# A change to a kernel

A Trainium2 kernel in raw Bass for eight cores. Each change is traced through the code before it is run; then its result is given, and at the end why.

## The inputs

From the reference program:

~~~python
kernel_name = 'mk_seq_preln_d1_jaxref_1024_ce47e1'
~~~

The reference program's inputs, by name, type and shape, before any split over the cores:

~~~text
L0_attn_x: float32 [16, 2048, 1024]
L0_attn_Wq: float32 [1024, 1024]
L0_attn_Wk: float32 [1024, 1024]
L0_attn_Wv: float32 [1024, 1024]
L0_attn_Wf1: float32 [1024, 128]
L0_attn_Wf2: float32 [128, 1024]
L0_attn_Wbeta: float32 [1024, 8]
L0_attn_Wog1: float32 [1024, 128]
L0_attn_Wog2: float32 [128, 1024]
L0_attn_norm_w: float32 [1024]
L0_attn_Wo: float32 [1024, 1024]
L0_ffn_w1: float32 [1024, 4096]
L0_ffn_b1: float32 [4096]
L0_ffn_w2: float32 [4096, 1024]
L0_ffn_b2: float32 [1024]
~~~

## The kernel

This version passes the check below. Parts that the changes do not touch are left out, as marked.

~~~python
import numpy as np
import ml_dtypes
from contextlib import ExitStack
import concourse.bass as bass
import concourse.mybir as mybir
from concourse.bass_utils import run_bass_kernel_spmd
F32 = mybir.dt.float32
BF16 = mybir.dt.bfloat16
AF = mybir.ActivationFunctionType
ALU = mybir.AluOpType
BF = ml_dtypes.bfloat16
AX = mybir.AxisListType.X
BATCH, NCORES, SEQ, D, H, HD = 16, 8, 2048, 1024, 8, 128
C, MACRO, FFN = 64, 256, 4096
# ... lines 15 to 20 left out
U = 32
# ... lines 22 to 26 left out
def build_program():
# ... lines 28 to 34 left out
    for nm, shp in (("w1", [D, FFN]), ("w2", [FFN, D])):
        wbf[nm] = nc.dram_tensor(f"wbf_{nm}", shp, BF16, kind="Internal")
# ... lines 37 to 56 left out
    with ExitStack() as ctx:
        def sb(cx, name, shape, dt=F32):
            return cx.enter_context(nc.sbuf_tensor(name, shape, dt))
        def sem(name):
            return ctx.enter_context(nc.semaphore(name))
        PS = [ctx.enter_context(nc.psum_tensor(f"PB{i}", [128, 512], F32)) for i in range(8)]
# ... lines 63 to 66 left out
        bank_full = [sem(f"bank_full{i}") for i in range(8)]
        bank_read = [sem(f"bank_read{i}") for i in range(8)]
        RING_D, RING_C = (0, 1, 2), (3, 4, 5, 6, 7)
        USE, fills, turns = {}, [0] * 8, {}
        def next_bank(ring, *key):
            turn = turns.get(ring, 0)
            turns[ring] = turn + 1
            b = ring[turn % len(ring)]
            fills[b] += 1
            USE[key] = (b, fills[b])
            return b, fills[b]
        def valid(m):
            return 0 <= m < NMA
        d_const, d_small, d_x = sem("d_const"), sem("d_small"), sem("d_x")
        d_wa, d_wb, d_nw = sem("d_wa"), sem("d_wb"), sem("d_nw")
        d_wq0, d_wk0, d_wv0 = sem("d_wq0"), sem("d_wk0"), sem("d_wv0")
        d_wqs, d_wks, d_wos = sem("d_wqs"), sem("d_wks"), sem("d_wos")
        d_stage = [sem("d_stage0"), sem("d_stage1")]
        d_wvs, d_ffn, d_vh = sem("d_wvs"), sem("d_ffn"), sem("d_vh")
# ... lines 86 to 98 stand in the diff
            Wf1 = sb(ca, "Wf1_bf", [128, 8 * HD], BF16)
            Wf2 = sb(ca, "Wf2_bf", [128, D], BF16)
# ... lines 101 to 103 left out
            mask = sb(ca, "mask", [128, C], BF16)
            rowsum = sb(ca, "rowsum", [128, 255], BF16)
            rowpick = sb(ca, "rowpick", [128, 8], BF16)
            keep = sb(ca, "keep", [128, 8 * (C + 1)], BF16)
# ... lines 108 to 113 stand in the diff
            lncol = sb(ca, "lncol", [128, 32])
            q = sb(ca, "q", [128, 2048], BF16)
            k = sb(ca, "k", [128, 2048], BF16)
            v = [sb(ca, f"v{i}", [128, 2048], BF16) for i in range(2)]
            y = sb(ca, "y", [128, 2048], BF16)
            foh = [sb(ca, f"foh{i}", [128, 512], BF16) for i in range(2)]
            lam = sb(ca, "lam", [128, U * (C + 1)])
            NE = 2
            E = [sb(ca, f"E{i}", [128, 8 * (C + 1)]) for i in range(NE)]
            Bt = [sb(ca, f"Bt{i}", [128, U * 128], BF16) for i in range(2)]
            Kt = sb(ca, "Kt", [128, U * 128], BF16)
            qd = [sb(ca, f"qd{i}", [128, U * C], BF16) for i in range(2)]
            Mx = sb(ca, "Mx", [128, 2048])
            Aq = sb(ca, "Aq", [128, U * C], BF16)
            Ktm = sb(ca, "Ktm", [128, U * 128], BF16)
            TT = sb(ca, "TT", [128, U * 128], BF16)
# ... lines 130 to 137 left out
            R = sb(ca, "R", [128, 16 * 128], BF16)
            W = sb(ca, "W", [128, 16 * 128], BF16)
# ... lines 140 to 147 left out
            Mb = Mx[:].bitcast(BF16)
# ... lines 149 to 151 left out
            def un(t, w):
                return t.rearrange("p (u w) -> p u w", w=w)
            M3, TT3, Tn3 = un(Mb, 128), un(TT[:], 128), un(Tn[:], 96)
# ... lines 155 to 158 left out
            S3b = un(S0b[:], 128)
            def two_steps(t, lo, n):
                a = t[:]
                return bass.AP(a.tensor, a.offset + lo, [list(a.ap[0]), [C + 1, 8], [1, n], [1, 2]])
# ... lines 163 to 169 stand in the diff
                    for j in range(4):
                        u = 4 * i + j
                        t = e.matmul(PS[b][:, j * 128:(j + 1) * 128], Bt[n % 2][:, u * 128:(u + 1) * 128],
# ... lines 173 to 189 left out
            def pe_gate(e, m):
                ob, on = USE["fo", m]
# ... lines 192 to 226 left out
            def pe_ss(e, d):
                b, n = next_bank(RING_D, "ss", d)
                e.wait_ge(bank_read[b], n - 1)
                e.wait_ge(a_sq, 4 * (d + 1))
                for s in range(2):
                    for h in range(8):
                        t = e.matmul(PS[b][:, s * 8 + h:s * 8 + h + 1],
                                     y[:, h * 256 + s * 128:h * 256 + (s + 1) * 128],
                                     onescol[:], start=True, stop=True)
                t.then_inc(bank_full[b], 1)
            def pe_fo(e, d):
                b, n = next_bank(RING_D, "fo", d)
                e.wait_ge(bank_read[b], n - 1)
                if d == 0:
                    e.wait_ge(d_small, 16 * 5)
                for i, Wt in enumerate((Wf1, Wog1)):
                    for kk in range(8):
                        t = e.matmul(PS[b][:, i * 256:(i + 1) * 256], Wt[:, kk * HD:(kk + 1) * HD],
                                     lnT[:, kk * MACRO:(kk + 1) * MACRO], start=(kk == 0), stop=(kk == 7))
                t.then_inc(bank_full[b], 1)
            def pe_v(e, d, i):
# ... lines 248 to 260 left out
            def pe_be(e, d):
                b, n = next_bank(RING_D, "be", d)
                e.wait_ge(bank_read[b], n - 1)
                for s in range(2):
                    for kk in range(8):
                        t = e.matmul(PS[b][:, s * 8:(s + 1) * 8],
                                     lnT[:, kk * MACRO + s * 128:kk * MACRO + (s + 1) * 128],
                                     Wbe[:, kk * H:(kk + 1) * H], start=(kk == 0), stop=(kk == 7))
                t.then_inc(bank_full[b], 1)
            def pe_f2(e, d, hp):
                if hp == 0:
                    ob, on = USE["fo", d]
# ... lines 273 to 280 left out
            def pe_steps(e, d):
                b, n = next_bank(RING_D, "cs", d)
                e.wait_ge(bank_read[b], n - 1)
                e.wait_ge(v_c, 3 * (d + 1))
                for c in range(2):
                    t = e.matmul(PS[b][:, c * 16:(c + 1) * 16], tosteps[:, c * 128:(c + 1) * 128],
                                 ceb[:, 16:32], start=True, stop=True)
                t.then_inc(bank_full[b], 1)
            def pe_merge(e, m, nm, hp):
                b, n = next_bank(RING_C, nm, m, hp)
                e.wait_ge(bank_read[b], n - 1)
                if nm == "Z1":
# ... lines 293 to 299 stand in the diff
                    if hp == 0:
                        e.wait_ge(v_sp, 2 * m + 2)
                        e.wait_ge(a_sp, 2 * m + 1)
                elif nm == "Z2":
                    ub, un_ = USE["U1", m, hp]
                    e.wait_ge(bank_read[ub], un_)
                    if hp == 0:
                        e.wait_ge(a_sp, 2 * m + 2)
                else:
                    zb, zn = USE["Z2", m, hp]
                    e.wait_ge(bank_read[zb], zn)
                    e.wait_ge(v_t21, 4 * m + hp + 1)
                for i in range(8):
                    u = 8 * hp + i
                    o = slice(i * 64, (i + 1) * 64)
                    if nm == "Z1":
# ... lines 316 to 323 stand in the diff
                t.then_inc(bank_full[b], 1)
            def pe_R(e, m, c):
                for g in range(4):
                    b, n = next_bank(RING_C, "R", m, c, g)
                    e.wait_ge(bank_read[b], n - 1)
                    if m or c:
                        e.wait_ge(g_s0b if g % 2 else a_s0b, 2 * (2 * m + c - 1) + g // 2 + 1)
# ... lines 331 to 389 left out
            def pe_lt(e, m):
                e.wait_ge(v_xn, 2 * (m + 1))
                for g in range(2):
# ... lines 393 to 395 left out
                    for i in range(8):
                        kk, s = 4 * g + i // 2, i % 2
                        t = e.transpose(psb(b)[:, i * 128:(i + 1) * 128],
                                        xn[:, s * D + kk * 128:s * D + (kk + 1) * 128], IDB)
                    t.then_inc(bank_full[b], 1)
            def pe_rs(e, m):
                b, n = next_bank(RING_D, "rs", m)
                e.wait_ge(bank_read[b], n - 1)
                for h in range(8):
                    e.wait_ge(a_ysq, 4 * m + h // 2 + 1)
                    t = e.matmul(PS[b][:, 0:MACRO], rowsum[:, 127 - h:255 - h],
                                 R[:, h * MACRO:(h + 1) * MACRO], start=(h == 0), stop=(h == 7))
                t.then_inc(bank_full[b], 1)
            def pe_out(e, m):
                e.wait_ge(v_hl, 2 * (m + 1))
# ... lines 411 to 432 left out
            def pe_a(e):
# ... lines 434 to 436 left out
                for it in range(-2, NMA):
# ... lines 438 to 502 stand in the diff
                    for half in range(2):
                        c0 = s * D + half * 512
                        e.bn_stats(lncol[:, 12 * s + 6 * half:12 * s + 6 * half + 6],
# ... lines 506 to 525 left out
            def dve_M(e, n):
                sb_, sn = USE["cs", n]
                e.wait_ge(bank_read[sb_], sn)
                for i in range(8):
                    b, f = USE["M", n, i]
                    e.wait_ge(bank_full[b], f)
                    if n:
                        zb, zn = USE["Z2", n - 1, i // 2]
                        e.wait_ge(bank_full[zb], zn)
                    u = 4 * i
# ... lines 536 to 541 stand in the diff
                if n:
                    ob, on = USE["O", n - 1, 1, 1]
                    e.wait_ge(bank_full[ob], on)
                mb = mask[:].unsqueeze(1).broadcast_to((128, 8, C))
                e.tensor_tensor(un(Aq[:, hp * 512:(hp + 1) * 512], C), un(PS[b][:], C), mb,
                                ALU.mult).then_inc(bank_read[b], 1)
# ... lines 548 to 560 left out
            def elim(e, n, lo, hi):
# ... lines 562 to 598 left out
            def dve_scan(e, d, hp):
                sl = slice(hp * 8 * (C + 1), (hp + 1) * 8 * (C + 1))
                e.wait_ge(a_lam, 8 * d + 2 * hp + 2)
                e.tensor_tensor_scan(lam[:, sl], keep[:], lam[:, sl], 0.0, ALU.mult,
                                     ALU.add).then_inc(v_scan, 1)
            def dve_ss(e, d):
                b, n = USE["ss", d]
                e.wait_ge(bank_full[b], n)
                if d:
                    e.wait_ge(a_rv, 2 * d)
                    e.wait_ge(v_c, 3 * d)
                e.tensor_copy(ssc[:], PS[b][:, 0:16]).then_inc(bank_read[b], 1)
            def dve_c(e, d):
# ... lines 612 to 618 left out
                e.scalar_tensor_tensor(ceb[:, 16:32], ssc[:], EPS_K, ceb[:, 0:16],
                                       ALU.add, ALU.mult).then_inc(v_ss, 1)
                e.wait_ge(v_ss, d + 1)
                e.reciprocal(ceb[:, 16:32], ceb[:, 16:32]).then_inc(v_c, 1)
                e.wait_ge(v_c, 3 * d + 2)
                e.tensor_scalar(ceb[:, 16:32], ceb[:, 16:32], -2.0, None, ALU.mult).then_inc(v_c, 1)
            def dve_steps(e, d):
                b, n = USE["cs", d]
                p = 32 * (d % 3)
# ... lines 628 to 635 stand in the diff
                    e.wait_ge(bank_full[b], n)
                    e.tensor_copy(TT3[0:32, us, 32:64], p3[0:32, :, 0:32])
                    e.tensor_copy(TT3[64:96, us, 96:128], p3[64:96, :, 32:64]).then_inc(bank_read[b], 1)
                    e.wait_ge(bank_read[b], n)
                    e.transpose(Tn3[32:64, us, 0:32], TT3[0:32, us, 32:64]).then_inc(v_t21, 1)
            def dve_R(e, m, c):
# ... lines 642 to 653 left out
            def dve_SO(e, m, c):
                for g in range(4):
# ... lines 656 to 659 left out
                    ss = S0f[:, g * 512:(g + 1) * 512]
                    e.tensor_tensor(ss, PS[b][:], ss, ALU.add).then_inc(bank_read[b], 1)
                    if g % 2:
                        half = g // 2
                        b, n = USE["O", m, c, half]
                        e.wait_ge(bank_full[b], n)
                        if c == 0 and half == 0:
                            gb, gn = USE["gt", m, 3]
                            e.wait_ge(bank_read[gb], gn)
                            if m:
                                ob, on = USE["wo", m - 1, 3]
                                e.wait_ge(bank_full[ob], on)
                            if valid(m + 2):
                                sb_, sn = USE["ss", m + 2]
                                e.wait_ge(bank_full[sb_], sn)
                        ya = y[:].rearrange("p (a c t) -> p a c t", c=2, t=C)[:, 8 * half:8 * half + 8, c, :]
                        ga = gate[:].rearrange("p (a c t) -> p a c t", c=2, t=C)[:, 8 * half:8 * half + 8, c, :]
                        e.scalar_tensor_tensor(ya, ga, 1.0, un(PS[b][:], C), ALU.add,
                                               ALU.mult).then_inc(bank_read[b], 1)
            def dve_hl(e, m):
                e.wait_ge(a_rms, 2 * (m + 1))
# ... lines 681 to 694 left out
            def dve_wo(e):
# ... lines 696 to 708 left out
                e.memset(TT[:], 0.0).then_inc(v_set, 1)
# ... lines 710 to 715 stand in the diff
                dve_norm(e, 0)
                dve_lt(e, 0)
                for it in range(-2, NMA):
                    m, n, d = it, it + 1, it + 2
# ... lines 720 to 769 stand in the diff
                        dve_wo(e)
            def act_ln(e, m):
                e.wait_ge(v_ln, 6 * (m + 1))
                e.activation(lncol[:, 28:30], lncol[:, 25:29:2], AF.Ln, bias=epsc[:, 0:1]).then_inc(a_ln, 1)
                e.wait_ge(a_ln, 2 * m + 1)
                if m:
                    e.wait_ge(v_xn, 2 * m)
                e.activation(lncol[:, 30:32], lncol[:, 28:30], AF.Exp, scale=-0.5).then_inc(a_ln, 1)
            def act_Kt(e, n, hp):
                b, f = USE["Kt", n, hp]
                e.wait_ge(bank_full[b], f)
                if n:
                    sb_, sn = USE["S", n - 1, 1, 3]
# ... lines 783 to 786 left out
            def act_gate(e, m):
                for hp in range(4):
                    b, n = USE["gt", m, hp]
                    e.wait_ge(bank_full[b], n)
                    if m:
                        ob, on = USE["O", m - 1, 1, hp // 2]
                        e.wait_ge(bank_read[ob], on)
                    e.activation(gate[:, hp * 512:(hp + 1) * 512], PS[b][:], AF.Tanh,
                                 scale=0.5).then_inc(bank_read[b], 1)
            def act_q(e, d, hp):
# ... lines 797 to 809 stand in the diff
                if d and hp == 0:
                    sb_, sn = USE["ss", d - 1]
                    e.wait_ge(bank_full[sb_], sn)
                    if d >= 3:
                        ob, on = USE["wo", d - 3, 3]
                        e.wait_ge(bank_full[ob], on)
                e.activation(y[:, hp * 512:(hp + 1) * 512], ks, AF.Square).then_inc(a_sq, 1)
            def act_fo(e, d):
                b, n = USE["fo", d]
                e.wait_ge(bank_full[b], n)
                if d >= 2:
                    gb, gn = USE["gt", d - 2, 3]
                    e.wait_ge(bank_full[gb], gn)
                e.copy(foh[d % 2][:], PS[b][:]).then_inc(bank_read[b], 1)
            def act_v(e, d):
                for i in range(4):
                    b, n = USE["v", d, i]
                    e.wait_ge(bank_full[b], n)
                    if d >= 2 and i == 0:
                        e.wait_ge(d_vh, 64 * (d - 1))
                    e.activation(v[d % 2][:, i * 512:(i + 1) * 512], PS[b][:], AF.Silu).then_inc(bank_read[b], 1)
            def act_be(e, d):
                b, n = USE["be", d]
                e.wait_ge(bank_full[b], n)
                if d:
                    e.wait_ge(v_c, 3 * d)
                e.activation(ceb[:, 0:16], PS[b][:, 0:16], AF.Exp, scale=-1.0).then_inc(bank_read[b], 1)
            def act_f2(e, d, hp):
                b, n = USE["f2", d, hp]
                e.wait_ge(bank_full[b], n)
                if d == 0 and hp == 0:
                    e.wait_ge(g_set, 1)
                l3 = lam3[:, 8 * hp:8 * hp + 8, 1:C + 1]
                e.activation(l3, un(PS[b][:], C), AF.Exp, scale=-1.0).then_inc(bank_read[b], 1)
                e.wait_ge(bank_read[b], n)
                e.activation(l3, l3, AF.Ln, bias=epsc[:, 3:4]).then_inc(a_lam, 2)
            def act_rv(e, d):
                p = 16 * (d % 2)
                b, n = USE["ss", d]
                e.wait_ge(bank_read[b], n)
                if d >= 2:
                    e.wait_ge(g_v, 2 * (d - 1))
# ... lines 852 to 864 stand in the diff
                e.wait_ge(v_scan, 4 * (d + 1))
                p = 32 * (d % 3)
                if d >= 3:
# ... lines 868 to 873 stand in the diff
                    if n:
                        b, f = USE["U2", n - 1, 3]
                        e.wait_ge(bank_full[b], f)
                    else:
                        e.wait_ge(g_set, 5)
                    dst, src, blocks = Tn3, cN3, (1, 2)
                else:
# ... lines 881 to 885 left out
                    dst, src, blocks = TT3, cT3, (2, 0)
# ... lines 887 to 890 left out
            def act_merge(e, m, nm, hp):
# ... lines 892 to 946 left out
            def act_out(e, m, i):
# ... lines 948 to 955 left out
                e.copy(po[:, (i % 2) * 512:(i % 2 + 1) * 512], PS[b][:]).then_inc(bank_read[b], 1)
            def act_a(e):
                e.wait_ge(v_set, 1)
                act_ln(e, 0)
                for it in range(-2, NMA):
# ... lines 961 to 1064 stand in the diff
                def dc(g):
                    return dcol[:, p + 8 * g + c:p + 8 * g + 8:2].unsqueeze(2).broadcast_to((128, 4, 128))
                for g in (1, 3):
                    b, n = USE["S", m, c, g]
                    e.wait_ge(bank_read[b], n)
                    ob, on = USE["O", m, c, g // 2]
                    e.wait_ge(bank_full[ob], on)
                    e.tensor_tensor(S3b[:, 4 * g:4 * g + 4, :], S3[:, 4 * g:4 * g + 4, :], dc(g),
                                    ALU.mult).then_inc(g_s0b, 1)
                for g in range(4):
                    if g % 2 == 0:
                        e.wait_ge(a_s0b, 2 * (2 * m + c) + g // 2 + 1)
                    else:
                        e.wait_ge(g_s0b, 2 * (2 * m + c) + g // 2 + 1)
                    s3 = S3[:, 4 * g:4 * g + 4, :]
                    e.tensor_tensor(s3, s3, dc(g), ALU.mult).then_inc(g_dec, 1)
# ... lines 1081 to 1086 stand in the diff
                        e.wait_ge(bank_read[b], n)
                    v3 = un(v[d % 2][:, s * D:(s + 1) * D], 128)
                    e.tensor_tensor(v3, v3, rv[:, p + 8 * s:p + 8 * s + 8].unsqueeze(2).broadcast_to((128, 8, 128)),
                                    ALU.mult).then_inc(g_v, 1)
            def pool_lane_init(e, n):
                if n:
                    e.wait_ge(v_tr, 2 * n)
# ... lines 1094 to 1109 stand in the diff
                                wh[nm].ap().rearrange("(k p) j -> p k j", p=128)
                                ).then_inc(d_wq0 if nm == "Wq" else d_wk0, 16)
                for dst, nm, w in ((Wf1, "Wf1", HD), (Wog1, "Wog1", HD), (Wbe, "Wbeta", H)):
                    e.dma_start(dst[:].rearrange("p (k j) -> p k j", k=8),
                                wh[nm].ap().rearrange("(k p) j -> p k j", p=128)).then_inc(d_small, 16)
                for dst, nm in ((Wf2, "Wf2"), (Wog2, "Wog2")):
                    e.dma_start(dst[:], wh[nm].ap()).then_inc(d_small, 16)
# ... lines 1117 to 1125 left out
                for it in range(-2, NMA):
                    m, n, d = it, it + 1, it + 2
                    vm, vn, vd = valid(m), valid(n), valid(d)
                    if it in (2, 5):
                        nm = "w1" if it == 2 else "w2"
# ... lines 1131 to 1147 stand in the diff
                if m:
                    e.wait_ge(v_xn, 2 * m)
                e.dma_start(xs[:].rearrange("p (s d) -> p s d", s=2),
                            x_h.ap()[:, m * TOK:(m + 1) * TOK, :].rearrange("s t d -> t s d")).then_inc(d_x, 16)
            def sp_vh(e, n):
                e.wait_ge(g_v, 2 * (n + 1))
                if n:
                    b, f = USE["W", n - 1, 1, 3]
                    e.wait_ge(bank_full[b], f)
                else:
                    e.wait_ge(g_set, 5)
                for s in range(2):
                    for c in range(2):
                        e.dma_start(Vh[1::2, (2 * s + c) * 1024:(2 * s + c + 1) * 1024],
                                    v[n % 2][c * C:(c + 1) * C, s * D:(s + 1) * D]).then_inc(d_vh, 16)
            def sync_a(e):
                sp_x(e, 0)
                for dst, src in ((ident, c_ident), (mask, c_mask), (rowsum, c_rowsum),
                                 (rowpick, c_rowpick), (keep, c_keep), (tosteps, c_tosteps)):
                    e.dma_start(dst[:], src.ap()).then_inc(d_const, 16)
# ... lines 1168 to 1191 left out
                for it in range(-1, NMA):
                    m, n, d = it, it + 1, it + 2
                    vm, vn, vd = valid(m), valid(n), valid(d)
# ... lines 1195 to 1198 left out
                    if vm and vd:
                        b, f = USE["k", d, 3]
                        e.wait_ge(bank_full[b], f)
                        if it == 0:
                            e.wait_ge(d_wks, 16)
                            e.wait_ge(d_wos, 32)
                        e.dma_start(WB[:], wbf["Wo"].ap()).then_inc(d_wb, 16)
                    if valid(d + 1):
                        b, f = USE["v", d, 3]
                        e.wait_ge(bank_full[b], f)
                        e.dma_start(WA[:], wbf["Wq"].ap()).then_inc(d_wa, 16)
                    if vn:
                        sp_vh(e, n)
                    if valid(it + 4):
                        sp_x(e, it + 4)
                    if vm:
                        for i in range(4):
                            s, j = i // 2, i % 2
                            b, f = USE["wo", m, i]
# ... lines 1218 to 1456 left out
~~~

## The check

Each version is built for the chip and then run in the instruction-level simulator with its race detector on. The run must end, and the outputs must be finite and agree with the reference within bounds. A version can fail by a data race, a semaphore race, a deadlock, NaN or inf, wrong values, a read of memory that it has not written, or a refusal by the build. The simulator fills memory that was never written with NaN and refuses most reads of bytes that still belong to an earlier tile.

## Change 1, to the kernel above

~~~diff
--- before.py
+++ after.py
@@ -86,13 +86,12 @@
         d_x2 = [sem("d_x2a"), sem("d_x2b")]
         a_ln, a_sq, a_lam, a_e, a_dc, a_rv = (sem(n) for n in (
             "a_ln", "a_sq", "a_lam", "a_e", "a_dc", "a_rv"))
-        a_s0b, a_ysq, a_rms, a_sp = (sem(n) for n in ("a_s0b", "a_ysq", "a_rms", "a_sp"))
+        a_s0b, a_ysq, a_rms, a_sp, a_z = (sem(n) for n in ("a_s0b", "a_ysq", "a_rms", "a_sp", "a_z"))
         v_set, v_wo, v_ln, v_xn, v_cmp, v_lm, v_el = (sem(n) for n in (
             "v_set", "v_wo", "v_ln", "v_xn", "v_cmp", "v_lm", "v_el"))
-        v_tr, v_sp, v_t21, v_scan, v_c, v_hl, v_ss = (sem(n) for n in (
-            "v_tr", "v_sp", "v_t21", "v_scan", "v_c", "v_hl", "v_ss"))
-        g_set, g_mul, g_dec, g_s0b, g_v, g_t, g_z = (sem(n) for n in (
-            "g_set", "g_mul", "g_dec", "g_s0b", "g_v", "g_t", "g_z"))
+        v_tr, v_sp, v_t21, v_scan, v_c, v_hl, v_ss, v_mul = (sem(n) for n in (
+            "v_tr", "v_sp", "v_t21", "v_scan", "v_c", "v_hl", "v_ss", "v_mul"))
+        g_set, g_dec, g_s0b, g_v, g_t = (sem(n) for n in ("g_set", "g_dec", "g_s0b", "g_v", "g_t"))
         with ExitStack() as ca:
             WA = sb(ca, "WA", [128, 8 * D], BF16)
             WB = sb(ca, "WB", [128, 8 * D], BF16)
@@ -108,6 +107,7 @@
             onescol = sb(ca, "onescol", [128, 1], BF16)
             nw = sb(ca, "nw", [128, 8])
             epsc = sb(ca, "epsc", [128, 4])
+            zcol = sb(ca, "zcol", [128, 1])
             xs = sb(ca, "xs", [128, 2 * D])
             cNf = sb(ca, "cNf", [128, 1024])
             lnT = sb(ca, "lnT", [128, 8 * MACRO], BF16)
@@ -163,7 +163,7 @@
             def pe_M(e, n):
                 for i in range(8):
                     hp = i // 2
-                    e.wait_ge(g_mul, 12 * n + 3 * hp + 3)
+                    e.wait_ge(v_mul, 12 * n + 3 * hp + 3)
                     b, f = next_bank(RING_C, "M", n, i)
                     if f > 1:
                         e.wait_ge(bank_read[b], f - 1)
@@ -293,7 +293,7 @@
                     if hp == 0:
                         e.wait_ge(v_sp, 2 * m + 1)
                         if m:
-                            e.wait_ge(g_z, 4 * m)
+                            e.wait_ge(a_z, 3 * m)
                 elif nm == "U1":
                     zb, zn = USE["Z1", m, hp]
                     e.wait_ge(bank_read[zb], zn)
@@ -316,8 +316,8 @@
                         t = e.matmul(PS[b][:, o], Mb[:, u * 128:(u + 1) * 128], TT4[:, u, :, 1, :],
                                      start=True, stop=True)
                     elif nm == "Z2":
-                        t = e.matmul(PS[b][:, o], Mb[:, u * 128:(u + 1) * 128],
-                                     TT[:, u * 128 + 64:(u + 1) * 128], start=True, stop=True)
+                        t = e.matmul(PS[b][:, o], Mb[64:128, u * 128:(u + 1) * 128],
+                                     TT[64:128, u * 128 + 64:(u + 1) * 128], start=True, stop=True)
                     else:
                         t = e.matmul(PS[b][0:96, o], Tn[:, u * 96:(u + 1) * 96],
                                      R[:, u * 64:(u + 1) * 64], start=True, stop=True)
@@ -438,65 +438,65 @@
                     m, n, d = it, it + 1, it + 2
                     vm, vn, vd = valid(m), valid(n), valid(d)
                     if vm:
-                        pe_gate(e, m)
-                    if vd:
-                        pe_qk(e, d, "q", 0)
-                        pe_qk(e, d, "q", 1)
-                    if vm:
                         for hp in range(4):
                             pe_merge(e, m, "Z1", hp)
-                    for half in range(2):
-                        if vd:
-                            pe_qk(e, d, "q", 2 + half)
-                        if vm:
-                            pe_merge(e, m, "U1", 2 * half)
-                            pe_merge(e, m, "U1", 2 * half + 1)
-                    for half in range(2):
-                        if vd:
-                            pe_qk(e, d, "k", half)
-                        if vm:
-                            pe_merge(e, m, "Z2", 2 * half)
-                            pe_merge(e, m, "Z2", 2 * half + 1)
-                    for half in range(2):
-                        if vd:
-                            pe_qk(e, d, "k", 2 + half)
-                        if vm:
-                            pe_merge(e, m, "U2", 2 * half)
-                            pe_merge(e, m, "U2", 2 * half + 1)
-                    if vd:
-                        pe_fo(e, d)
-                        pe_ss(e, d)
+                    if vd:
+                        pe_qk(e, d, "q", 0)
+                    if vm:
+                        for hp in range(4):
+                            pe_merge(e, m, "U1", hp)
+                    if vd:
+                        pe_qk(e, d, "q", 1)
+                    if vm:
+                        for hp in range(4):
+                            pe_merge(e, m, "Z2", hp)
+                    if vd:
+                        pe_qk(e, d, "q", 2)
+                    if vm:
+                        for hp in range(4):
+                            pe_merge(e, m, "U2", hp)
                     if vn:
                         pe_M(e, n)
-                    if vd:
-                        for i in range(4):
-                            pe_v(e, d, i)
-                        pe_be(e, d)
+                    if vm:
+                        pe_gate(e, m)
+                    if vd:
+                        pe_qk(e, d, "q", 3)
+                        pe_qk(e, d, "k", 0)
                     if vm:
                         pe_R(e, m, 0)
                     if vd:
-                        pe_f2(e, d, 0)
-                        pe_f2(e, d, 1)
+                        pe_qk(e, d, "k", 1)
                     if vm:
                         pe_W(e, m, 0)
                         pe_SO(e, m, 0)
                     if vd:
-                        pe_f2(e, d, 2)
-                        pe_f2(e, d, 3)
+                        pe_qk(e, d, "k", 2)
                     if vm:
                         pe_R(e, m, 1)
+                    if vd:
+                        pe_qk(e, d, "k", 3)
+                    if vm:
                         pe_W(e, m, 1)
                         pe_SO(e, m, 1)
                     if vn:
                         pe_Kt(e, n)
                     if vd:
-                        pe_steps(e, d)
+                        pe_ss(e, d)
+                        pe_fo(e, d)
                     if vm:
                         pe_rs(e, m)
+                    if vd:
+                        for i in range(4):
+                            pe_v(e, d, i)
+                        pe_be(e, d)
+                        for hp in range(4):
+                            pe_f2(e, d, hp)
                     if valid(it + 3):
                         pe_lt(e, it + 3)
                     if vm:
                         pe_out(e, m)
+                    if vd:
+                        pe_steps(e, d)
             def dve_stats(e, m):
                 e.wait_ge(d_x, 16 * (m + 1))
                 for s in range(2):
@@ -536,6 +536,35 @@
                     p = 32 * (n % 3)
                     cb = cc[:, p + u:p + u + 4].unsqueeze(2).broadcast_to((128, 4, 128))
                     e.tensor_tensor(M3[:, u:u + 4, :], un(PS[b][:], 128), cb, ALU.mult).then_inc(bank_read[b], 1)
+            def mul_done(j):
+                return 12 * (j // 8) + 3 * (j % 8 // 2) + 2 + j % 2
+            def dve_mul(e, n, hp):
+                us = slice(hp * 1024, (hp + 1) * 1024)
+                ks = k[:, hp * 512:(hp + 1) * 512].rearrange("p (u t) -> p u t", t=C)
+                k2 = ks.unsqueeze(3).broadcast_to((128, 8, C, 2))
+                j = 8 * n + 2 * hp
+                Em, Ep = E[j % NE], E[(j + 1) % NE]
+                b, f = USE["k", n, hp]
+                e.wait_ge(bank_read[b], f)
+                b, f = USE["q", n, hp]
+                e.wait_ge(bank_read[b], f)
+                if n >= 2:
+                    b, f = USE["R", n - 2, 1, hp]
+                    e.wait_ge(bank_full[b], f)
+                    b, f = USE["O", n - 2, 1, hp // 2]
+                    e.wait_ge(bank_full[b], f)
+                if n:
+                    b, f = USE["Aq", n - 1, hp]
+                    e.wait_ge(bank_full[b], f)
+                e.wait_ge(a_e, j + 1)
+                e.tensor_tensor(Bt[n % 2][:, us].rearrange("p (u t s) -> p u t s", t=C, s=2), k2,
+                                two_steps(Em, 0, C), ALU.mult).then_inc(v_mul, 1)
+                e.tensor_tensor(un(qd[n % 2][:, hp * 512:(hp + 1) * 512], C),
+                                un(q[:, hp * 512:(hp + 1) * 512], C),
+                                un(Em[:], C + 1)[:, :, 1:C + 1], ALU.mult).then_inc(v_mul, 1)
+                e.wait_ge(a_e, j + 2)
+                e.tensor_tensor(Kt[:, us].rearrange("p (u t s) -> p u t s", t=C, s=2), k2,
+                                two_steps(Ep, 0, C), ALU.mult).then_inc(v_mul, 1)
             def dve_Aq(e, n, hp):
                 b, f = USE["Aq", n, hp]
                 e.wait_ge(bank_full[b], f)
@@ -628,8 +657,8 @@
                 e.wait_ge(bank_full[b], n)
                 e.tensor_copy(cc[:, p:p + 32].rearrange("p (h s c) -> p c s h", h=8, s=2),
                               PS[b][:, 0:32].rearrange("p (c s h) -> p c s h", c=2, s=2)).then_inc(bank_read[b], 1)
-            def dve_merge(e, m):
-                for hp in range(4):
+            def dve_merge(e, m, half):
+                for hp in (2 * half, 2 * half + 1):
                     us = slice(8 * hp, 8 * hp + 8)
                     b, n = USE["U1", m, hp]
                     p3 = un(PS[b][:], 64)
@@ -710,6 +739,7 @@
             def dve_a(e):
                 for i, val in enumerate((EPS_LN, EPS_K, EPS_RMS, 1.0)):
                     t = e.memset(epsc[:, i:i + 1], val)
+                e.memset(zcol[:], 0.0)
                 t.then_inc(v_set, 1)
                 e.memset(onescol[:], 1.0).then_inc(v_set, 1)
                 dve_stats(e, 0)
@@ -720,50 +750,56 @@
                     vm, vn, vd, vl = valid(m), valid(n), valid(d), valid(it + 3)
                     if vl:
                         dve_stats(e, it + 3)
-                    if vm:
-                        dve_merge(e, m)
-                    if vd:
-                        dve_ss(e, d)
                     if vn:
+                        dve_mul(e, n, 0)
+                    if vm:
+                        dve_merge(e, m, 0)
+                    if vn:
+                        dve_mul(e, n, 1)
+                    if vm:
+                        dve_merge(e, m, 1)
+                    if vn:
+                        dve_mul(e, n, 2)
+                        dve_mul(e, n, 3)
                         dve_M(e, n)
                         dve_compact(e, n)
                     if vm:
-                        dve_R(e, m, 0)
-                    if vm:
-                        dve_SO(e, m, 0)
-                    if vm:
-                        dve_R(e, m, 1)
-                    if vd:
-                        dve_scan(e, d, 0)
-                        dve_scan(e, d, 1)
-                    if vm:
-                        dve_SO(e, m, 1)
-                    if vd:
-                        dve_scan(e, d, 2)
-                        dve_scan(e, d, 3)
-                        dve_c(e, d)
+                        for c in range(2):
+                            dve_R(e, m, c)
+                            dve_SO(e, m, c)
                     if vn:
                         for hp in range(4):
                             dve_Aq(e, n, hp)
-                        elim(e, n, 0, 11)
-                    if vd:
-                        dve_steps(e, d)
+                    if vd:
+                        dve_ss(e, d)
+                    if vn:
+                        elim(e, n, 0, 10)
+                    if vm:
+                        dve_hl(e, m)
                     if vl:
                         dve_norm(e, it + 3)
                     if vn:
-                        elim(e, n, 11, 15)
-                    if vm:
-                        dve_hl(e, m)
+                        elim(e, n, 10, 14)
                     if vl:
                         dve_lt(e, it + 3)
-                    if vn:
-                        elim(e, n, 15, 17)
                     for half in range(2):
                         if vm:
                             dve_bc(e, m, 2 * half)
                             dve_bc(e, m, 2 * half + 1)
                         if vn:
-                            elim(e, n, 17 + 7 * half, 24 + 7 * half)
+                            elim(e, n, 14 + 4 * half, 18 + 4 * half)
+                    for half in range(2):
+                        if vd:
+                            dve_scan(e, d, 2 * half)
+                            dve_scan(e, d, 2 * half + 1)
+                        if vn and half == 0:
+                            elim(e, n, 22, 26)
+                    if vd:
+                        dve_c(e, d)
+                    if vn:
+                        elim(e, n, 26, 31)
+                    if vd:
+                        dve_steps(e, d)
                     if vn:
                         dve_lanes_out(e, n)
                     if it == -2:
@@ -797,13 +833,13 @@
                 b, n = USE["q", d, hp]
                 e.wait_ge(bank_full[b], n)
                 if d:
-                    e.wait_ge(g_mul, 12 * (d - 1) + 3 * hp + 2)
+                    e.wait_ge(v_mul, 12 * (d - 1) + 3 * hp + 2)
                 e.activation(q[:, hp * 512:(hp + 1) * 512], PS[b][:], AF.Silu).then_inc(bank_read[b], 1)
             def act_k(e, d, hp):
                 b, n = USE["k", d, hp]
                 e.wait_ge(bank_full[b], n)
                 if d:
-                    e.wait_ge(g_mul, 12 * (d - 1) + 3 * hp + 3)
+                    e.wait_ge(v_mul, 12 * (d - 1) + 3 * hp + 3)
                 ks = k[:, hp * 512:(hp + 1) * 512]
                 e.activation(ks, PS[b][:], AF.Silu).then_inc(bank_read[b], 1)
                 e.wait_ge(bank_read[b], n)
@@ -852,13 +888,11 @@
                 e.activation(rv[:, p:p + 16], ssc[:], AF.Ln, bias=epsc[:, 1:2]).then_inc(a_rv, 1)
                 e.wait_ge(a_rv, 2 * d + 1)
                 e.activation(rv[:, p:p + 16], rv[:, p:p + 16], AF.Exp, scale=-0.5).then_inc(a_rv, 1)
-            def mul_done(j):
-                return 12 * (j // 8) + 3 * (j % 8 // 2) + 2 + j % 2
             def act_e(e, d, idx):
                 hp, j = idx // 2, 8 * d + idx
                 e.wait_ge(v_scan, 4 * d + hp + 1)
                 if j >= NE:
-                    e.wait_ge(g_mul, mul_done(j - NE))
+                    e.wait_ge(v_mul, mul_done(j - NE))
                 e.activation(E[j % NE][:], lam[:, hp * 520:(hp + 1) * 520], AF.Exp,
                              scale=1.0 if idx % 2 else -1.0).then_inc(a_e, 1)
             def act_dc(e, d):
@@ -868,6 +902,15 @@
                     e.wait_ge(g_dec, 8 * (d - 2))
                 e.activation(dcol[:, p:p + 32].unsqueeze(2), lam3[:, :, C:C + 1], AF.Exp,
                              scale=-1.0).then_inc(a_dc, 1)
+            def act_clear(e, m):
+                b, n = USE["U2", m, 3]
+                e.wait_ge(bank_full[b], n)
+                b, n = USE["W", m, 1, 3]
+                e.wait_ge(bank_full[b], n)
+                z3 = zcol[:].unsqueeze(2)
+                e.copy(Tn3[32:64, :, 0:32], z3[32:64].broadcast_to((32, U, 32))).then_inc(a_z, 1)
+                e.copy(TT3[0:32, :, 32:64], z3[0:32].broadcast_to((32, U, 32))).then_inc(a_z, 1)
+                e.copy(TT3[0:96, :, 96:128], z3[0:96].broadcast_to((96, U, 32))).then_inc(a_z, 1)
             def act_spread_T(e, n, which):
                 if which == "n":
                     e.wait_ge(v_tr, 2 * n + 2)
@@ -961,104 +1004,67 @@
                     m, n, d = it, it + 1, it + 2
                     vm, vn, vd = valid(m), valid(n), valid(d)
                     if vm:
-                        act_gate(e, m)
-                    if vd:
-                        act_q(e, d, 0)
-                        act_q(e, d, 1)
-                    if vm:
                         act_spread_T(e, m, "n")
+                    if vn:
+                        act_e(e, n, 0)
+                        act_e(e, n, 1)
+                    if vm:
                         for hp in range(4):
                             act_merge(e, m, "Z1", hp)
                         act_spread_T(e, m, "t")
-                    if vd:
-                        act_q(e, d, 2)
+                    if vn:
+                        for idx in range(2, 6):
+                            act_e(e, n, idx)
+                    if vm:
+                        for hp in range(4):
+                            act_merge(e, m, "Z2", hp)
+                    if vn:
+                        act_e(e, n, 6)
+                        act_e(e, n, 7)
+                        act_dc(e, n)
+                    if vm:
+                        for hp in range(4):
+                            act_merge(e, m, "U2", hp)
+                    if vd:
+                        for hp in range(3):
+                            act_q(e, d, hp)
+                    if vm:
+                        act_gate(e, m)
+                    if vd:
                         act_q(e, d, 3)
-                    for half in range(2):
+                        act_k(e, d, 0)
+                    for c in range(2):
+                        if vd and c == 0:
+                            act_k(e, d, 1)
+                        if vm:
+                            for g in range(4):
+                                act_W(e, m, c, g)
+                            act_S(e, m, c, 0)
+                            act_S(e, m, c, 2)
                         if vd:
-                            act_k(e, d, half)
-                        if vm:
-                            act_merge(e, m, "Z2", 2 * half)
-                            act_merge(e, m, "Z2", 2 * half + 1)
-                    for half in range(2):
-                        if vd:
-                            act_k(e, d, 2 + half)
-                        if vm:
-                            act_merge(e, m, "U2", 2 * half)
-                            act_merge(e, m, "U2", 2 * half + 1)
-                    if vd:
-                        act_fo(e, d)
-                        act_v(e, d)
-                        act_be(e, d)
-                        act_f2(e, d, 0)
-                    if vm:
-                        for g in range(4):
-                            act_W(e, m, 0, g)
-                    if vd:
-                        act_f2(e, d, 1)
-                    if vm:
-                        act_S(e, m, 0, 0)
-                        act_S(e, m, 0, 2)
-                    if vd:
-                        act_f2(e, d, 2)
-                        act_f2(e, d, 3)
-                        act_rv(e, d)
-                    if vm:
-                        for g in range(4):
-                            act_W(e, m, 1, g)
-                        act_S(e, m, 1, 0)
-                        act_S(e, m, 1, 2)
-                    if vd:
-                        act_e(e, d, 0)
-                        act_e(e, d, 1)
-                    if valid(it + 3):
-                        act_ln(e, it + 3)
+                            act_k(e, d, 2 + c)
                     for hp in range(4):
                         if vn:
                             act_Kt(e, n, hp)
                         if vm:
                             act_ysq(e, m, hp)
                     if vd:
-                        act_dc(e, d)
+                        act_fo(e, d)
+                        act_v(e, d)
+                    if valid(it + 3):
+                        act_ln(e, it + 3)
                     if vm:
                         act_rms(e, m)
-                    for i in range(4):
-                        if vd:
-                            act_e(e, d, 2 + i)
-                    for i in range(4):
-                        if vm:
+                    if vd:
+                        act_be(e, d)
+                        for hp in range(4):
+                            act_f2(e, d, hp)
+                        act_rv(e, d)
+                    if vm:
+                        if valid(m + 1):
+                            act_clear(e, m)
+                        for i in range(4):
                             act_out(e, m, i)
-                        if vd and i % 2:
-                            act_e(e, d, 6 + i // 2)
-            def pool_mul(e, d, idx):
-                hp, j = idx // 2, 8 * d + idx
-                ks = k[:, hp * 512:(hp + 1) * 512].rearrange("p (u t) -> p u t", t=C)
-                k2 = ks.unsqueeze(3).broadcast_to((128, 8, C, 2))
-                us = slice(hp * 1024, (hp + 1) * 1024)
-                e.wait_ge(a_e, j + 1)
-                Ex = E[j % NE]
-                if idx % 2:
-                    if d:
-                        b, w = USE["Aq", d - 1, hp]
-                        e.wait_ge(bank_full[b], w)
-                    dst = Kt
-                else:
-                    b, w = USE["k", d, hp]
-                    e.wait_ge(bank_read[b], w)
-                    if d >= 2:
-                        b, w = USE["R", d - 2, 1, hp]
-                        e.wait_ge(bank_full[b], w)
-                    dst = Bt[d % 2]
-                d4 = dst[:, us].rearrange("p (u t s) -> p u t s", t=C, s=2)
-                e.tensor_tensor(d4, k2, two_steps(Ex, 0, C), ALU.mult).then_inc(g_mul, 1)
-                if idx % 2 == 0:
-                    b, w = USE["q", d, hp]
-                    e.wait_ge(bank_read[b], w)
-                    if d >= 2:
-                        b, w = USE["O", d - 2, 1, hp // 2]
-                        e.wait_ge(bank_full[b], w)
-                    e.tensor_tensor(un(qd[d % 2][:, hp * 512:(hp + 1) * 512], C),
-                                    un(q[:, hp * 512:(hp + 1) * 512], C),
-                                    un(Ex[:], C + 1)[:, :, 1:C + 1], ALU.mult).then_inc(g_mul, 1)
             def pool_state(e, m, c):
                 p = 32 * (m % 3)
                 e.wait_ge(a_dc, m + 1)
@@ -1081,6 +1087,8 @@
             def pool_v(e, d):
                 p = 16 * (d % 2)
                 e.wait_ge(a_rv, 2 * d + 2)
+                b, n = USE["M", d, 0]
+                e.wait_ge(bank_full[b], n)
                 for s in range(2):
                     for j in range(2):
                         b, n = USE["v", d, 2 * s + j]
@@ -1094,16 +1102,6 @@
                 e.memset(Tl[:], 0.0).then_inc(g_t, 1)
                 e.wait_ge(g_t, 2 * n + 1)
                 e.memset(Tl[:, 0:1024:33], 1.0).then_inc(g_t, 1)
-            def pool_clear(e, m):
-                b, n = USE["U2", m, 3]
-                e.wait_ge(bank_full[b], n)
-                b, n = USE["W", m, 1, 3]
-                e.wait_ge(bank_full[b], n)
-                e.wait_ge(g_dec, 8 * (m + 1))
-                blocks = (Tn3[32:64, :, 0:32], TT3[0:32, :, 32:64], TT3[64:96, :, 96:128], TT3[0:64, :, 64:128])
-                for i, blk_ in enumerate(blocks):
-                    e.memset(blk_, 0.0).then_inc(g_z, 1)
-                    e.wait_ge(g_z, 4 * m + i + 1)
             def pool_a(e):
                 for dst, nm in ((WA, "Wq"), (WB, "Wk")):
                     e.dma_start(dst[:].rearrange("p (k j) -> p k j", k=8),
@@ -1131,17 +1129,10 @@
                         e.dma_start(wbf[nm].ap(), wh[nm].ap()).then_inc(d_ffn, 16)
                     if vn:
                         pool_lane_init(e, n)
-                    if vm:
-                        pool_state(e, m, 0)
-                    if vd:
-                        pool_v(e, d)
-                    if vm:
-                        pool_state(e, m, 1)
-                        if valid(m + 1):
-                            pool_clear(e, m)
-                    if vd:
-                        for idx in range(8):
-                            pool_mul(e, d, idx)
+                        pool_v(e, n)
+                    if vm:
+                        for c in range(2):
+                            pool_state(e, m, c)
             def tok_rows(h, m, s):
                 return h.ap()[s, m * TOK:(m + 1) * TOK, :]
             def sp_x(e, m):
~~~

### Trace

1. Hunks in order.
 - Semaphores: `a_z` and `v_mul` arrive; `g_mul` and `g_z` go.
 - `zcol` [128,1] F32 is added.
 - `pe_M` waits `v_mul` in place of `g_mul`; Z1 waits `a_z, 3 * m` in place of `g_z, 4 * m`.
 - The Z2 matmul contracts only partitions 64:128 of `Mb` and `TT`.
 - `pe_a` is reordered. With `vm`, `pe_qk(e, d, "k", 1..3)` now sits among R, W and SO; `pe_ss(e, d)` moves behind `pe_SO(e, m, 1)` and `pe_Kt`.
 - `dve_mul` (Bt, qd, Kt; three `v_mul` increments per hp) replaces `pool_mul`.
 - `dve_merge` is split into halves.
 - `dve_a` is reordered; `dve_ss(e, d)` comes after both `dve_SO` calls.
 - `act_q` and `act_k` wait `v_mul`; `act_e` moves one iteration later.
 - `act_clear` on ScalarE replaces `pool_clear`.
 - `act_a` is reordered; `pool_v` handles n and waits `bank_full` of `M`.

2. `v_mul` numbering. Per hp, `dve_mul` counts 12n+3hp+1 (Bt), +2 (qd), +3 (Kt). `pe_M` needs +3, `act_q` +2, `act_k` +3. `mul_done` gives 2 for j=0 (both readers of Em done), 3 for j=1, 5 for j=2. These agree with the increments. `pool_mul`'s waits on `USE["k"]`, `USE["q"]`, `USE["R", n-2]`, `USE["O", n-2]` and `USE["Aq", n-1]` all reappear in `dve_mul`, so the removal loses none.

3. `zcol`: its memset carries no increment, and `t.then_inc(v_set, 1)` hangs on the epsc memset before it. Could ScalarE read it early? `act_clear` waits for `bank_full` of `W`, m, 1, 3. That PE work depends on far later VectorE increments, beginning with the onescol memset behind `zcol` and the `v_mul` counts. VectorE is a strict FIFO in the Trainium skill's PSUM page, and epsc's first three memsets rest on the same order. The value is old by the time it is read.

4. Does the narrower clear leave stale data that matters? The old clear covered TT3[0:64, :, 64:128] and TT3[64:96, :, 96:128]. The new one covers TT3[0:96, :, 96:128] and leaves TT3[0:64, :, 64:96]. Z2 now reads only `TT[64:128, u * 128 + 64:(u + 1) * 128]`, so it misses those bytes. Z1 reads `TT4[:, u, :, 1, :]`; the definition of TT4 is left out, but odd 32-column blocks would be 32:64 and 96:128, both cleared. Operands of Z2 both start at partition 64 with K=64, a permitted row position, and its bank waits for `bank_read[b]` at n-1, so no earlier row tile is still writing there.

5. First iterations. At it=-2 only d=0 is valid: q, k, ss, fo, v, be, f2, then `pe_lt(e, 1)`, then steps on the PE. `pe_ss(0)` waits `a_sq` 4, given by four `act_k` calls that need only PE banks. At it=-1, n=0 and d=1: `dve_mul(0,0)` waits `a_e` 1, `act_e(0,0)` waits `v_scan` 1, which it=-2 supplied; then `pe_M(0)` proceeds. No cycle shows in the printed lines here, because no `vm` block runs.

6. At it=0, m=0, n=1, d=2 (a valid d, since the loops name it=2 and 5). `y` has two uses: `act_k` writes the squares of k(d) into it for `pe_ss`, and `dve_SO(m)` writes the gated output. What separates them? In `dve_SO`, for c=0 and half=0:
 `if valid(m + 2): sb_, sn = USE["ss", m + 2]` and `e.wait_ge(bank_full[sb_], sn)`.
 So VectorE, inside `dve_SO(0, 0)` at g=1, waits for `ss` of d=2. This line is unchanged by the diff.

7. Where is `pe_ss(e, 2)` now? Before the change it stood ahead of `pe_M`, `pe_R` and `pe_SO`. Now the PE order is R(0,0), k1, W(0,0), SO(0,0), k2, R(0,1), k3, W(0,1), SO(0,1), Kt(1), then ss(2). The PE must therefore pass `pe_R(e, 0, 1)` first.

8. What does `pe_R(0, 1)` need? With c=1, `if m or c` holds, and the wait is `g_s0b if g % 2 else a_s0b, 2 * (2 * m + c - 1) + g // 2 + 1`. For g=1 that is `g_s0b` ≥ 1; for g=3 it is `g_s0b` ≥ 2.
 `pool_state(0, 0)` produces these in `for g in (1, 3)`, each after `e.wait_ge(bank_read[b], n)` for `USE["S", 0, 0, g]`. That increment comes from `dve_SO`: `e.tensor_tensor(ss, PS[b][:], ss, ALU.add).then_inc(bank_read[b], 1)`.
 VectorE runs g=0 and g=1 of that add, then enters `if g % 2` and stops at the ss wait. The adds of g=2 and g=3 are behind it. Hence `bank_read` for S(0,0,3) never arrives, `g_s0b` stays at 1, and the PE stops in R(0,1) at g=3 or earlier.

9. Can the ss wait be met some other way? `sn` is the fill number that `next_bank(RING_D, "ss", d)` assigned, and `bank_full` rises by one per fill. Fills of one bank are issued in PE program order, so the count reaches `sn` only with the ss matmuls' own increment. No other fill substitutes.

10. A second closed loop supports it. `pe_ss(2)` waits `a_sq` 12, which needs `act_k(2, 3)`. In `act_a` that call follows `act_W(0, 1, g)` and `act_S(0, 1, ...)`, which need PE work of c=1. Those PE steps are blocked behind step 8. ScalarE thus also waits on VectorE.

11. Remaining places: `act_clear` waits only for U2 and W of the same m, both earlier on the PE, and Z1 of m+1 needs three `a_z` increments per m, which matches its three copies. `pool_v(n)` waits for `M` of n, on the PE before R. Neither precedes the stop at it=0.

12. Weighing: the cycle is VectorE (ss(2) wait in SO(0,0)) → PE (ss(2) behind R(0,1)) → Pool (`g_s0b` 2) → VectorE (S(0,0,3) add). Every edge is a printed line and holds on every schedule. It is met at the first full iteration, before any output is complete. No earlier certain fault was found. The forecast is a deadlock.

Verdict before the run: it deadlocks (chance of passing: 3 in 100).

### Result

The version deadlocked.

~~~text
DeadlockException: Deadlock detected!
simulate(): machine quiescent with 5 timeline(s) still parked — deadlock:
  Core 0: DVE waits for PE, PE waits for ACT, ACT waits for DVE.
  Core 0: DVE is stuck at I-14928 (EventSemaphore, just before kernel.py:706): bank_full1 (Sem101) is 19 and must be >= 20. PE I-1430 (Matmult, kernel.py:233) would add 1, but comes 234 instructions after I-1196, where PE is stuck; 167 more instructions would add to it.
  Core 0: PE is stuck at I-1196 (EventSemaphore, just before kernel.py:336): bank_read3 (Sem111) is 10 and must be >= 11. ACT I-20604 (TensorCopy, kernel.py:959) would add 1, but comes 22 instructions after I-20582, where ACT is stuck; 181 more instructions would add to it.
  Core 0: ACT is stuck at I-20582 (EventSemaphore, just before kernel.py:970): bank_read4 (Sem112) is 10 and must be >= 11. DVE I-14931 (TensorTensor, kernel.py:690) would add 1, but comes 3 instructions after I-14928, where DVE is stuck; 181 more instructions would add to it.
  Core 0: PL is stuck at I-24508 (EventSemaphore, just before kernel.py:1078): bank_read5 (Sem113) is 10 and must be >= 11. ACT I-20642 (TensorCopy, kernel.py:822) would add 1, but comes 60 instructions after I-20582, where ACT is stuck; 181 more instructions would add to it.
  Core 0: SP is stuck at I-25200 (EventSemaphore, just before kernel.py:1196): bank_full0 (Sem100) is 19 and must be >= 20. PE I-1230 (Matmult, kernel.py:222) would add 1, but comes 34 instructions after I-1196, where PE is stuck; 167 more instructions would add to it.
~~~

## Trying a fix

Steps 6 to 10 found it: DVE lacks `bank_full1` 20, the `ss` fill at kernel.py:233, behind PE's stop. Squares therefore move from `y` to idle `v[d % 2]`. Same kind of inversion: `rs` and `v` 2 share a bank, but ScalarE runs `act_rms` after `act_v`.

~~~diff
--- before.py
+++ after.py
@@ -232,5 +232,5 @@
                     for h in range(8):
                         t = e.matmul(PS[b][:, s * 8 + h:s * 8 + h + 1],
-                                     y[:, h * 256 + s * 128:h * 256 + (s + 1) * 128],
+                                     v[d % 2][:, h * 256 + s * 128:h * 256 + (s + 1) * 128],
                                      onescol[:], start=True, stop=True)
                 t.then_inc(bank_full[b], 1)
@@ -699,7 +699,4 @@
                                 ob, on = USE["wo", m - 1, 3]
                                 e.wait_ge(bank_full[ob], on)
-                            if valid(m + 2):
-                                sb_, sn = USE["ss", m + 2]
-                                e.wait_ge(bank_full[sb_], sn)
                         ya = y[:].rearrange("p (a c t) -> p a c t", c=2, t=C)[:, 8 * half:8 * half + 8, c, :]
                         ga = gate[:].rearrange("p (a c t) -> p a c t", c=2, t=C)[:, 8 * half:8 * half + 8, c, :]
@@ -844,11 +841,7 @@
                 e.activation(ks, PS[b][:], AF.Silu).then_inc(bank_read[b], 1)
                 e.wait_ge(bank_read[b], n)
-                if d and hp == 0:
-                    sb_, sn = USE["ss", d - 1]
-                    e.wait_ge(bank_full[sb_], sn)
-                    if d >= 3:
-                        ob, on = USE["wo", d - 3, 3]
-                        e.wait_ge(bank_full[ob], on)
-                e.activation(y[:, hp * 512:(hp + 1) * 512], ks, AF.Square).then_inc(a_sq, 1)
+                if d >= 2 and hp == 0:
+                    e.wait_ge(d_vh, 64 * (d - 1))
+                e.activation(v[d % 2][:, hp * 512:(hp + 1) * 512], ks, AF.Square).then_inc(a_sq, 1)
             def act_fo(e, d):
                 b, n = USE["fo", d]
@@ -1051,9 +1044,10 @@
                     if vd:
                         act_fo(e, d)
+                    if vm:
+                        act_rms(e, m)
+                    if vd:
                         act_v(e, d)
                     if valid(it + 3):
                         act_ln(e, it + 3)
-                    if vm:
-                        act_rms(e, m)
                     if vd:
                         act_be(e, d)
~~~

`dve_SO` no longer waits for `ss`, so S reads free R(0,1). `d_vh` at 64 * (d - 1) covers the earlier tenant of `v[d % 2]`, and the PE fills `v` after `ss`, so `act_v` overwrites read squares. No space is added. `act_rms` now frees the bank before `v` 2 needs it. The risks are a left-out reader of `v`, left-out waits in `act_rms`, and races the first deadlock hid. Chance of passing: 70 in 100.

The patched version passed the check.

The pass, in the simulator and not on a chip, confirms that the loop over `y` is cured and that `v[d % 2]` is free for the squares in time. The `act_rms` move was not tested alone: the shared bank of `rs` and `v` 2 rests on left-out `next_bank` and read lines, so that inversion is only likely. The move puts `act_v` behind `act_rms`; the reordering and both engine moves of the change stay.

## Why change 1 failed

A buffer with two uses ties the second writer to the first use's reader, so that reader may not be queued behind work that needs the second write or anything queued behind the wait in front of it. The rule comes from the code's waits and each engine's order, so a chip would hang too. In the earlier kernel `pe_ss` stood before `pe_M`, `pe_R` and `pe_SO`, and all `act_k` calls before `act_W`, which kept this loop from closing.

The trace in hindsight. Steps 6 to 8 decided it: the `ss` wait in `dve_SO(0, 0)` against `pe_ss` moved behind `pe_R(0, 1)`.

Step 12 names one edge that is a real wait but that the PE had not reached: "PE (ss(2) behind R(0,1)) → Pool (`g_s0b` 2)". The PE was parked on `bank_read3`, likely for the bank that O(0, 0, 0) filled, which VectorE reads right after the `ss` wait. Step 8's "at g=3 or earlier" allowed for this.

Step 10's ScalarE link is confirmed, with the stop already in c=0, likely in `act_S(0, 0, 2)`.

Step 11's "Neither precedes the stop at it=0" is too loose for `pool_v`: `pool_v(e, 1)` stands before `pool_state(e, 0, 0)` on Pool, which had passed it and was parked later, on `bank_read5`. This does not touch the forecast.

Step 4 rested on the left-out definition of `TT4`. The patched version passed with the narrower clear and the half-height Z2 unchanged, which bears that step out.

To carry over. When a matmul that drains a shared buffer is moved later on the PE, find every engine that waits for its bank before rewriting that buffer. Then check that nothing now ahead of the matmul needs work queued behind that wait.
